# A change to a kernel

A Trainium2 kernel in raw Bass. Each change is traced through the code before it is run; then its result is given, and at the end why.

## The inputs

From the reference program:

~~~python
kernel_name = 'mk_decoder_preln_d1_seqx_r8_3a9c43'
~~~

The reference program's inputs, by name, type and shape:

~~~text
x: float32 [16, 128, 256]
ctx_2048: float32 [16, 128, 256]
L0_attn_Wq: float32 [256, 256]
L0_attn_Wk: float32 [256, 64]
L0_attn_Wv: float32 [256, 64]
L0_attn_Wo: float32 [256, 256]
L0_attn_head_scales: float32 [8]
L0_xattn_time_decay: float32 [256]
L0_xattn_time_first: float32 [256]
L0_ffn_w_gate: float32 [1024, 256]
L0_ffn_w_up: float32 [1024, 256]
L0_ffn_w_down: float32 [256, 1024]
~~~

## The kernel

This version passes the check below. Parts that the changes do not touch are left out, as marked.

~~~python
from contextlib import ExitStack
import numpy as np
import concourse.bass as bass
from concourse import mybir
F32 = mybir.dt.float32
F32R = mybir.dt.float32r
BF16 = mybir.dt.bfloat16
ALU = mybir.AluOpType
ACT = mybir.ActivationFunctionType
AX = mybir.AxisListType
P = 128
NB = 16
C = 256
KC = C // P
H, KVH, DH = 8, 2, 32
REP = H // KVH
NQK = H + KVH
QKW = NQK * DH
PW = QKW + KVH * DH
# ... lines 20 to 27 left out
NP = NB // 2
TOK = 2 * P
T1 = P + 1
NW = 2 * FF
PIECES = NB - 4
PIECE = 3 * NW // PIECES
def need(eng, sem, count):
    if count <= 0:
        return
    eng.wait_ge(sem, count)
# ... lines 38 to 41 left out
    return ap.broadcast_to(shape)
def upto(count, n):
# ... lines 44 to 57 stand in the diff
        def sb(name, shape, dt=F32):
            return ctx.enter_context(nc.sbuf_tensor(name, shape, dt))
# ... lines 60 to 63 left out
        bank = [ctx.enter_context(nc.psum_tensor(f"bank{i}", [P, 512], F32)) for i in range(2)]
        wide = ctx.enter_context(nc.psum_tensor("wide", [P, 3, 1024], F32))
        x_res = sb("x_res", [P, NB, C])
# ... lines 67 to 71 left out
        ident = sb("ident", [P, P])
# ... lines 73 to 91 left out
        w_inv = sb("w_inv", [P, PIECES])
# ... lines 93 to 115 left out
        s_tern = sem("s_tern")
# ... lines 117 to 122 left out
        with ExitStack() as ph:
# ... lines 124 to 144 left out
            st6 = ph.enter_context(nc.sbuf_tensor("a_st6", [P, NB, 6], F32))
            mv = ph.enter_context(nc.sbuf_tensor("a_mv", [P, NB, 2], F32))
            ve = ph.enter_context(nc.sbuf_tensor("a_ve", [P, NB], F32))
            rstd = ph.enter_context(nc.sbuf_tensor("a_rstd", [P, NB], F32))
# ... lines 149 to 174 left out
            num = sa("b_num", [P, KC * P])
            dnm = sa("b_dnm", [P, KC * P])
            lnb = sa("b_ln", [P, KC * P])
            invb = sa("b_inv", [P, KC * P])
# ... lines 179 to 181 left out
            inv = sa("a_inv", [P, REP * P])
# ... lines 183 to 191 left out
            yt = bank[1][:, C:2 * C]
            names = ("st6 mv ve rstd xn t1 xT proj rot qk v hi lo dq dir tq qT s mx rows mrow grow cmx cmn "
                     "rab gm gd nm es geo eg pd pn vn ln inv att wo x1").split()
            A = {n: sem(f"sa_{n}") for n in names}
            names = "carry st6 eps mv ve rstd xn kt e en ev evn se sev num dnm ln inv y yt x2".split()
# ... lines 197 to 199 left out
        qm = two("c_qm", [P, 2 * C])
# ... lines 201 to 208 left out
        yo = two("c_yo", [P, C])
# ... lines 210 to 221 left out
        fac = sb("c_fac", [P, NB])
# ... lines 223 to 231 left out
        hx = [wide[:, 0, 0:512]] + [bank[1]] * (NP - 1)
        turn_qs = [wide[:, 0, 512:1024]] + [bank[0]] * (NP - 1)
# ... lines 234 to 237 left out
        names = ("st6 eps mv mneg shift ve rstd xn t x3T hx am amc rcp qs rs fac qm qb dg ts qT srow g u z sl h bf hi lo had "
                 "am2 r2 rcp2 qs2 os qm2 t2 q2T dn yo").split()
        D = {n: sem(f"sc_{n}") for n in names}
        s_y = [sem(f"s_y{i}") for i in range(2)]
        with ExitStack() as ph:
# ... lines 243 to 247 left out
            def _(sp):
                xv = t["x"].rearrange("b t c -> t b c")
                for g in range(4):
                    sp.dma_start(x_res[:, 4 * g:4 * g + 4, :], xv[:, 4 * g:4 * g + 4, :]).then_inc(s_xin[g], 16)
                    if g == 0:
                        sp.dma_start(ident[:, :], t["ident"]).then_inc(s_idn, 16)
# ... lines 254 to 279 left out
                for u in range(2, NB):
                    load(u, u % 2)
                for u in range(NP):
                    for i in range(2):
                        sp.wait_ge(D["yo"], 2 * u + i + 1)
                        sp.dma_start(out[2 * u + i, :, :], yo[i][:, :]).then_inc(s_y[i], 16)
                for i in range(2):
                    sp.wait_ge(s_y[i], 16 * NP)
            @block.gpsimd
            def _(pool):
# ... lines 290 to 296 left out
                def normal(u, p):
                    need(pool, D["xn"], 2 * (u - 1))
                    need(pool, D["ve"], u + 1)
                    need(pool, D["mneg"], u + 1)
                    nc.gpsimd.tensor_tensor(c_rstd[p][:, :], c_ve[p][:, :], neg_half[:, 0:2], ALU.pow).then_inc(D["rstd"], 1)
                    need(pool, D["rstd"], u + 1)
                    nc.gpsimd.tensor_tensor(shift[p][:, :], mneg[p][:, :], c_rstd[p][:, :], ALU.mult).then_inc(D["shift"], 1)
                def scales(u, p):
                    need(pool, D["rs"], u + 1)
# ... lines 306 to 314 stand in the diff
                        need(pool, A["lo"], 2 * (u - 1))
                        need(pool, A["hi"], 2 * (u - 1))
                        need(pool, A["dq"], 2 * (u - 1))
                        nc.gpsimd.tensor_tensor(qk[p][:, :], rot_c[p][:, :], rot_s[p][:, :], ALU.add).then_inc(A["qk"], 1)
                    if f is not None:
                        u, p = f
                        need(pool, A["hi"], 2 * (u + 1))
                        need(pool, A["tq"], u - 1)
                        qv = split_q[p][:, :].rearrange("t (h s d) -> t h s d", h=H, s=2)
                        nc.gpsimd.tensor_tensor(
                            qv[:, :, 1, :], qk[p][:, 0:H * DH].rearrange("t (h d) -> t h d", h=H),
                            qv[:, :, 0, :].bitcast(F32), ALU.subtract).then_inc(A["lo"], 1)
                        kv = split_k[p][:, :].rearrange("t (s g r d) -> t s g r d", s=2, g=KVH, r=4)
                        nc.gpsimd.tensor_tensor(
                            kv[:, 1], spread(qk[p][:, H * DH:QKW].rearrange("t (g d) -> t g d", g=KVH), 2, 4),
                            kv[:, 0].bitcast(F32), ALU.subtract).then_inc(A["lo"], 1)
                        if u < 3:
                            deviation(u + 1)
                    if c is not None:
                        u, p = c
                        need(pool, s_vT[p], 16 * (u // 2 + 1))
                        v = vT[p][:, :, :]
                        need(pool, B["sev"], u - 1)
                        need(pool, B["e"], KC * (u + 1))
                        nc.gpsimd.tensor_tensor(seg(ev_in[p], T1)[:, :, 1:T1], seg(e_in[p], T1)[:, :, 1:T1], v,
                                                ALU.mult).then_inc(B["ev"], 1)
# ... lines 341 to 348 stand in the diff
                        need(pool, B["ve"], u + 1)
                        nc.gpsimd.tensor_tensor(brstd[p][:, :], bve[p][:, :], neg_half[:, 0:1], ALU.pow).then_inc(B["rstd"], 1)
# ... lines 351 to 356 left out
                def feed(f, m, h, b):
                    if f is not None:
                        normal(*f)
                    if m is not None:
                        low(*m, 0)
                    if m is not None:
                        low(*m, 1)
                    if f is not None:
                        scales(*f)
                    if m is not None:
# ... lines 367 to 373 stand in the diff
                act.wait_ge(s_init, 13)
                def ternary(n):
# ... lines 376 to 380 left out
                    nc.scalar.activation(w_tern_all[:, bass.ts(n, PIECE)], raw, ACT.Sign,
                                         bias=unround_c[:, :]).then_inc(s_tern, 1)
# ... lines 383 to 386 left out
                def high(u, p, j):
                    need(act, D["bf"], 2 * (4 * u + j + 1))
                    if j == 0:
                        need(act, D["had"], 2 * (u - 1))
                        need(act, A["dir"], NB)
# ... lines 392 to 401 left out
                def normed(u, p):
# ... lines 403 to 409 stand in the diff
                def turned(u, p):
                    need(act, D["t"], u + 1)
                    need(act, D["hx"], u - 1)
                    nc.scalar.copy(x3T[p][:, :], c_turn[:, :]).then_inc(D["x3T"], 1)
                def rounded(u, p):
                    need(act, D["qs"], u + 1)
                    need(act, D["qb"], u - 1)
                    for i in range(2):
                        nc.scalar.activation(qm[p][:, i * C:(i + 1) * C], hx[u][:, i * C:(i + 1) * C], ACT.Identity,
                                             scale=qs[p][:, i:i + 1], bias=round_c[:, :]).then_inc(D["qm"], 1)
                    need(act, D["qm"], 2 * (u + 1))
                    need(act, D["ts"], u - 1)
                    nc.scalar.activation(qb[p][:, :], qm[p][:, :], ACT.Identity, bias=round_m[:, :]).then_inc(D["qb"], 1)
                def channels(u, p):
                    need(act, D["ts"], u + 1)
                    need(act, D["u"], 4 * (u - 1))
# ... lines 426 to 435 stand in the diff
                        need(act, A["proj"], u - 1)
# ... lines 437 to 456 left out
                    if c is not None:
# ... lines 458 to 467 left out
                                                 bias=guard_n[:, k:k + 1]).then_inc(B["e"], 1)
# ... lines 469 to 476 stand in the diff
                        need(act, A["tq"], u - 1)
# ... lines 478 to 486 left out
                    if b is not None:
                        u, p = b
                        need(act, A["pd"], u + 1)
                        need(act, A["inv"], u - 1)
                        nc.scalar.activation(lnd[p][:, :], pv_den[:, :], ACT.Ln).then_inc(A["ln"], 1)
                        need(act, A["ln"], u + 1)
                        need(act, A["att"], u - 1)
                        nc.scalar.activation(inv[p][:, :], lnd[p][:, :], ACT.Exp, scale=-1.0).then_inc(A["inv"], 1)
                    if d is not None:
                        u, p = d
                        need(act, B["dnm"], u + 1)
                        need(act, B["inv"], u - 1)
                        nc.scalar.activation(lnb[p][:, :], dnm[p][:, :], ACT.Ln).then_inc(B["ln"], 1)
                        need(act, B["ln"], u + 1)
                        need(act, B["y"], u - 1)
                        nc.scalar.activation(invb[p][:, :], lnb[p][:, :], ACT.Exp, scale=-1.0).then_inc(B["inv"], 1)
                    if m is not None:
# ... lines 504 to 511 stand in the diff
                        need(act, A["nm"], u - 1)
# ... lines 513 to 527 left out
                def feed(f, m, h, b):
                    if m is not None:
                        silu(*m, 0)
                    if f is not None:
                        normed(*f)
                    if m is not None:
                        silu(*m, 1)
                    if m is not None:
                        high(*m, 0)
                    if f is not None:
                        turned(*f)
                    if b is not None:
                        scale2(*b, 1)
                    if m is not None:
                        high(*m, 1)
                    if m is not None:
                        silu(*m, 2)
                    if b is not None:
                        turned2(*b, 1)
                    if f is not None:
                        rounded(*f)
                    if h is not None:
                        scale2(*h, 0)
                    if m is not None:
                        high(*m, 2)
                    if m is not None:
                        silu(*m, 3)
                    if f is not None:
                        channels(*f)
                    if h is not None:
                        turned2(*h, 0)
                    if m is not None:
                        high(*m, 3)
# ... lines 561 to 567 stand in the diff
                pe.wait_ge(s_init, 13)
                pe.wait_ge(s_idn, 16)
                def gate_up(u, p, j):
                    if j == 0:
                        need(pe, D["qT"], u + 1)
                        need(pe, D["srow"], u + 1)
                        pe.wait_ge(s_tern, PIECES)
                    for w, dst, s_free, s_done in ((w_tern[0], gate, "z", "g"), (w_tern[1], up, "h", "u")):
                        need(pe, D[s_free], 4 * u + j)
                        for m in range(2):
                            blk = j + FQ * m
                            for k in range(KC):
                                mm = nc.tensor.matmul(dst[:, m * TOK:(m + 1) * TOK],
                                                      w[:, k * FF + blk * P:k * FF + blk * P + P],
                                                      q_T[p][:, k * TOK:(k + 1) * TOK], start=(k == 0), stop=(k == KC - 1))
                        mm.then_inc(D[s_done], 1)
                def hadamard(u, p, i, half):
                    need(pe, D["hi"], 4 * u + 2 * half + 2)
                    need(pe, D["lo"], 4 * u + 2 * half + 2)
                    if half == 0:
                        need(pe, B["en"], KC * NB)
                        need(pe, D["q2T"], 2 * (u - 1) + i + 1)
                    for j in (2 * half, 2 * half + 1):
                        for m in range(2):
                            for part, a in enumerate((h_hi, h_lo)):
                                mm = nc.tensor.matmul(wide[:, 1 + i, m * 512:(m + 1) * 512],
                                                      a[p][:, j + FQ * m, i * P:(i + 1) * P], had512[:, j, :],
                                                      start=(j == 0 and part == 0), stop=(j == FQ - 1 and part == 1))
                    if half == 1:
                        mm.then_inc(D["had"], 1)
                def turn2(u, p, i):
                    need(pe, D["qm2"], 2 * u + i + 1)
                    for k in range(FB):
                        mm = nc.tensor.transpose(wide[:, 1 + i, k * P:k * P + P], qm2[i][:, k * P:k * P + P], ident[:, :])
                    mm.then_inc(D["t2"], 1)
                def project_down(u, p, i):
                    need(pe, D["q2T"], 2 * u + i + 1)
                    for k in range(FB):
                        mm = nc.tensor.matmul(down[i], q2T[i][:, k * P:k * P + P], w_tern[2][:, k * C:(k + 1) * C],
                                              start=(k == 0), stop=(k == FB - 1))
                    mm.then_inc(D["dn"], 1)
                def turn_x(u, p):
                    need(pe, D["xn"], 2 * (u + 1))
                    need(pe, D["srow"], u)
                    need(pe, A["att"], NB - 2 if u == 0 else NB)
                    for k in range(KC):
                        for i in range(2):
                            at = (2 * k + i) * P
                            mm = nc.tensor.transpose(c_turn[:, at:at + P], c_xn[p][:, i, k * P:k * P + P], ident[:, :])
                    mm.then_inc(D["t"], 1)
                def transformed(u, p):
                    need(pe, D["x3T"], u + 1)
                    if u == 0:
                        pe.wait_ge(s_cst, 4)
                        need(pe, A["grow"], NB)
                    else:
# ... lines 624 to 630 stand in the diff
                                                  had256[:, k, :], start=(k == 0), stop=(k == KC - 1))
                    mm.then_inc(D["hx"], 1)
                def turned_back(u, p):
                    need(pe, D["qb"], u + 1)
                    need(pe, D["yo"], 2 * (u - 3) + 1)
                    for k in range(KC):
                        for i in range(2):
                            at = (2 * k + i) * P
                            nc.tensor.transpose(turn_q[u][:, at:at + P], qb[p][:, i * C + k * P:i * C + k * P + P], ident_b[:, :])
                    need(pe, D["dg"], u + 1)
                    nc.tensor.matmul(turn_s[u], ones[:, :], dg[p][:, :], start=True, stop=True).then_inc(D["ts"], 1)
# ... lines 642 to 648 stand in the diff
                        for half in range(2):
                            nc.tensor.matmul(scores[:, half * 512:half * 512 + 512], ident_b[:, :], mask_ts[:, :],
                                             start=True, stop=True)
                        for part in range(2):
                            for j in range(H // 2):
                                for half in range(2):
# ... lines 655 to 657 left out
                                    mm = nc.tensor.matmul(scores[:, col:col + P], qkT[p][r, j * P:j * P + P],
                                                          qkT[p][r, kc:kc + P], start=False,
                                                          stop=True, skip_group_check=True)
                        mm.then_inc(A["s"], 1)
                    if f is not None:
                        u, p = f
                        need(pe, A["xn"], u + 1)
                        need(pe, A["att"], u - 2)
# ... lines 666 to 673 stand in the diff
                        for half in range(2):
                            nc.tensor.matmul(scoresT[:, half * 512:half * 512 + 512], ident_b[:, :], mask_st[:, :],
# ... lines 676 to 684 left out
                    if m is not None:
                        u, p = m
                        need(pe, A["mx"], u + 1)
                        nc.tensor.transpose(rows[0:8, 0:P], mx[p][:, :], ident[:, :])
                        need(pe, A["dir"], u + 1)
                        nc.tensor.transpose(rows[0:8, P:2 * P], proj_d[p][:, 0:H], ident[:, :])
                        nc.tensor.transpose(rows[0:8, 2 * P:3 * P], proj_d[p][:, H:2 * H], ident[:, :]).then_inc(A["rows"], 1)
                    if f is not None:
# ... lines 693 to 696 left out
                        need(pe, A["x1"], u - 2)
                        need(pe, B["x2"], u - 4)
# ... lines 699 to 703 left out
                        for k in range(KC):
                            mm = nc.tensor.matmul(pj[:, 0:PW], xT[p][:, k * P:k * P + P], w_qkv[:, k, :],
                                                  start=(k == 0), stop=(k == KC - 1))
# ... lines 707 to 714 stand in the diff
                        need(pe, A["eg"], upto(u + 2, NB))
                        need(pe, B["en"], KC * u)
                        for k in range(KC):
                            mm = nc.tensor.transpose(kt[:, k * P:k * P + P], bxn[p][:, k * P:k * P + P], ident[:, :])
                        mm.then_inc(B["kt"], 1)
                    if m is not None:
                        u, p = m
                        need(pe, A["mrow"], 2 * (u + 1))
                        for h in range(H):
                            mm = nc.tensor.matmul(scoresT[:, h * P:h * P + P], pick_neg[:, h * P:h * P + P],
                                                  m_row[p][:, :], start=False, stop=True,
                                                  skip_group_check=True)
                        mm.then_inc(A["nm"], 1)
                    if b is not None:
# ... lines 729 to 737 left out
                        need(pe, A["x1"], u)
                        need(pe, B["x2"], u - 2)
                        for den in (True, False):
                            for q in range(2 * KVH):
# ... lines 742 to 745 left out
                                mm = nc.tensor.matmul(o, lhs, e[:, :, g * 2 * P:(g + 1) * 2 * P], start=True, stop=True)
                            mm.then_inc(A["pd" if den else "pn"], 1)
                    if m is not None:
# ... lines 749 to 757 left out
                        for g in range(2):
                            mm = nc.tensor.matmul(geo[:, g * 512:g * 512 + 512], k_row[p][:, :],
                                                  g_diag[p][:, g * 512:g * 512 + 512], start=False, stop=True,
                                                  skip_group_check=True)
                        mm.then_inc(A["geo"], 1)
                    if f is not None:
# ... lines 764 to 770 left out
                        for j, sp in enumerate([split_q[p]] * 4 + [split_k[p]] * 4):
# ... lines 772 to 779 stand in the diff
                            pe.wait_ge(s_wox, REP)
                        need(pe, A["att"], u + 1)
                        need(pe, A["ln"], u + 1)
                        for i in range(REP):
# ... lines 784 to 800 stand in the diff
                        gate_up(*m, 0)
                    if h is not None:
                        hadamard(*h, 0, 0)
                    if m is not None:
                        gate_up(*m, 1)
                    if h is not None:
                        hadamard(*h, 0, 1)
                    if f is not None:
                        turn_x(*f)
                    if m is not None:
                        gate_up(*m, 2)
                    if f is not None:
                        transformed(*f)
                    if b is not None:
                        turn2(*b, 1)
                        if f is None:
                            need(pe, D["srow"], NP)
                            need(pe, D["yo"], 2 * b[0] - 1)
                        project_down(*b, 0)
                    if h is not None:
                        hadamard(*h, 1, 0)
                    if m is not None:
                        gate_up(*m, 3)
                    if f is not None:
                        turned_back(*f)
                    if h is not None:
                        turn2(*h, 0)
                        hadamard(*h, 1, 1)
                    if b is not None:
# ... lines 830 to 836 stand in the diff
                nc.vector.memset(ones[:, :], 1.0).then_inc(s_init, 1)
# ... lines 838 to 849 left out
                def statistics(g):
                    dve.wait_ge(s_xin[g], 16)
                    for u in range(4 * g, 4 * g + 4):
                        nc.vector.bn_stats(st6[:, u, :], x_res[:, u, :]).then_inc(A["st6"], 1)
# ... lines 854 to 857 left out
                    nc.vector.tensor_scalar(ve[:, 4 * g:4 * g + 4], mv[:, 4 * g:4 * g + 4, 1], LN_EPS, None,
                                            ALU.add).then_inc(A["ve"], 1)
# ... lines 860 to 862 left out
                def gated(u, p, j):
# ... lines 864 to 871 left out
                    nc.vector.scalar_tensor_tensor(out=two_(z[j % 2][:, :]), in0=two_(gate), scalar=w_scale[:, 0:1],
                                                   in1=spread(s_row[p][:, :], 1, 2), op0=ALU.mult, op1=ALU.mult).then_inc(D["z"], 1)
                def hidden(u, p, j):
# ... lines 875 to 878 left out
                    nc.vector.tensor_tensor(hh[j % 2][:, :], up, sl[j % 2][:, :], ALU.mult).then_inc(D["h"], 1)
# ... lines 880 to 883 left out
                    nc.vector.tensor_tensor(hb[j % 2][:, 0:TOK], lo, hi, ALU.add).then_inc(D["bf"], 1)
# ... lines 885 to 891 left out
                def factors(u, p, i):
# ... lines 893 to 897 left out
                    nc.vector.tensor_scalar(r2[p][:, c], am2[p][:, c], fac[:, bass.ds(n, 1)], Q_EPS,
                                            ALU.mult, ALU.max).then_inc(D["r2"], 1)
# ... lines 900 to 902 left out
                    need(dve, D["yo"], n - 3 + 2 * i)
                    nc.vector.tensor_scalar(os_[p][:, c], r2[p][:, c], w_scale[:, 2:3], 1.0 / 127.0,
                                            ALU.mult, ALU.mult).then_inc(D["os"], 1)
                    need(dve, D["rcp2"], n + 1)
                    need(dve, D["qm2"], n - 3 + 2 * i)
                    nc.vector.scalar_tensor_tensor(out=qs2[p][:, c], in0=rcp2[p][:, c], scalar=127.0, in1=fac[:, bass.ds(n, 1)],
                                                   op0=ALU.mult, op1=ALU.mult).then_inc(D["qs2"], 1)
                def residual(u, p, i):
# ... lines 911 to 913 left out
                    nc.vector.scalar_tensor_tensor(out=yo[i][:, :], in0=down[i], scalar=os_[p][:, i:i + 1],
                                                   in1=x_res[:, 2 * u + i, :], op0=ALU.mult, op1=ALU.add).then_inc(D["yo"], 1)
                def pair_stats(u, p):
                    need(dve, B["x2"], 2 * u + 2)
                    need(dve, D["mv"], 2 * (u - 1))
                    for i in range(2):
                        nc.vector.bn_stats(c_st6[p][:, i, :], x_res[:, 2 * u + i, :]).then_inc(D["st6"], 1)
                    need(dve, D["rstd"], u - 1)
                    need(dve, D["xn"], 2 * (u - 1))
                    need(dve, D["st6"], 2 * (u + 1))
                    nc.vector.memset(c_ve[p][:, :], LN_EPS).then_inc(D["eps"], 1)
                    for i in range(2):
                        nc.vector.bn_aggr(c_mv[p][:, i, :], c_st6[p][:, i, :]).then_inc(D["mv"], 1)
                    need(dve, D["eps"], u + 1)
                    need(dve, D["mv"], 2 * (u + 1))
                    nc.vector.tensor_scalar(mneg[p][:, :], c_mv[p][:, :, 0], -1.0, None, ALU.mult).then_inc(D["mneg"], 1)
                    nc.vector.tensor_tensor(c_ve[p][:, :], c_mv[p][:, :, 1], c_ve[p][:, :], ALU.add).then_inc(D["ve"], 1)
                def pair_scale(u, p):
                    need(dve, D["hx"], u + 1)
                    need(dve, D["amc"], u - 1)
                    nc.vector.tensor_reduce(am[p][:, :], hx[u].rearrange("t (i c) -> t i c", i=2), AX.X, ALU.max,
                                            apply_absolute_value=True).then_inc(D["am"], 1)
                    need(dve, D["am"], u + 1)
                    need(dve, D["rs"], u - 1)
                    nc.vector.tensor_scalar(amc[p][:, :], am[p][:, :], Q_EPS, None, ALU.max).then_inc(D["amc"], 1)
                    need(dve, D["amc"], u + 1)
                    nc.vector.reciprocal(rcp[p][:, :], amc[p][:, :]).then_inc(D["rcp"], 1)
                    need(dve, D["rcp"], u + 1)
                    need(dve, D["qm"], 2 * (u - 1))
                    nc.vector.tensor_scalar(qs[p][:, :], rcp[p][:, :], 127.0, None, ALU.mult).then_inc(D["qs"], 1)
                    need(dve, D["dg"], u - 1)
                    need(dve, D["fac"], u - 1)
# ... lines 946 to 952 stand in the diff
                        need(dve, A["rows"], u - 1)
                        nc.vector.tensor_reduce(mx[p][:, :], scores[:, :].rearrange("t (h s) -> t h s", h=H),
                                                AX.X, ALU.max).then_inc(A["mx"], 1)
                    if c is not None:
# ... lines 957 to 959 left out
                        nc.vector.tensor_scalar(bxn[p][:, :], x_res[:, u, :], bmv[p][:, 0:1], brstd[p][:, :],
                                                ALU.subtract, ALU.mult).then_inc(B["xn"], 1)
                    if d is not None:
# ... lines 963 to 965 left out
                        nc.vector.tensor_tensor_scan(sum_e[p][:, :], decay[:, :], e_in[p][:, :], 0.0,
                                                     ALU.mult, ALU.add).then_inc(B["se"], 1)
                        need(dve, B["ev"], u + 1)
                        need(dve, B["num"], u)
                        nc.vector.tensor_tensor_scan(sum_ev[p][:, :], decay[:, :], ev_in[p][:, :], 0.0,
                                                     ALU.mult, ALU.add).then_inc(B["sev"], 1)
# ... lines 972 to 980 left out
                    if f is not None:
# ... lines 982 to 984 left out
                        nc.vector.tensor_tensor(rot_c[p][:, :], pj[:, 0:QKW], cos_t[:, :], ALU.mult).then_inc(A["rot"], 1)
                        half = lambda a: a.rearrange("t (h s d) -> t h s d", h=NQK, s=2)
                        for s in range(2):
                            nc.vector.tensor_tensor(half(rot_s[p][:, :])[:, :, s, :], half(pj[:, 0:QKW])[:, :, 1 - s, :],
                                                    half(sin_t[:, :])[:, :, s, :], ALU.mult).then_inc(A["rot"], 1)
# ... lines 990 to 997 stand in the diff
                                                     k_row[p][0:8, 0:1], ALU.min, ALU.min).then_inc(A["cmn"], 1)
                        need(dve, A["cmx"], u + 1)
                        nc.vector.tensor_tensor(ra[p][:, :], g_row[p][0:8, :], cmax[p][:, :], ALU.mult).then_inc(A["rab"], 1)
                        need(dve, A["cmn"], u + 1)
                        nc.vector.tensor_tensor(rb[p][:, :], g_row[p][0:8, :], cmin[p][:, :], ALU.mult).then_inc(A["rab"], 1)
# ... lines 1003 to 1007 left out
                        nc.vector.tensor_tensor(*diagonal(p), ALU.mult).then_inc(A["gd"], 1)
                    if d is not None:
# ... lines 1010 to 1012 left out
                        need(dve, B["ln"], u)
                        nc.vector.tensor_tensor(seg(dnm[p], P), seg(sum_e[p], T1)[:, :, 0:P], seg(e_now[p], P),
                                                ALU.add).then_inc(B["dnm"], 1)
# ... lines 1016 to 1018 left out
                        nc.vector.tensor_tensor(seg(num[p], P), seg(sum_ev[p], T1)[:, :, 0:P], seg(ev_now[p], P),
                                                ALU.add).then_inc(B["num"], 1)
                    if f is not None:
# ... lines 1022 to 1027 left out
                        nc.vector.tensor_tensor(dv[:, 0:H, :], qv[:, 0:H, 0:3], d3, ALU.mult).then_inc(A["dq"], 1)
                        nc.vector.tensor_tensor(
                            dv[:, H:2 * H, :].rearrange("t (g i) d -> t g i d", g=KVH),
                            spread(qv[:, H:NQK, 0:3], 2, REP),
                            d3.rearrange("t (g i) d -> t g i d", g=KVH), ALU.mult).then_inc(A["dq"], 1)
                        need(dve, A["dq"], 2 * (u + 1))
                        need(dve, A["rows"], u - 1)
                        nc.vector.tensor_reduce(proj_d[p][:, :], dv, AX.X, ALU.add).then_inc(A["dir"], 1)
                    if e is not None and e[0] == 2:
                        dve.wait_ge(s_wold, 4 * KVH * 16)
                        nc.vector.tensor_scalar(head_mix[0:64, :], hs_in[0:64, :], -1.0, 1.0, ALU.mult, ALU.add).then_inc(s_mix, 1)
                        nc.vector.tensor_copy(head_mix[64:P, :], hs_in[64:P, :]).then_inc(s_mix, 1)
                        dve.wait_ge(s_mix, 2)
                        for i, h in enumerate((0, 2, 1, 3)):
                            nc.vector.tensor_scalar(w_o[:, i, :], w_o_raw[:, h, :], head_mix[:, h:h + 1], None,
                                                    ALU.mult).then_inc(s_wox, 1)
                    if e is not None and e[0] == 5:
# ... lines 1045 to 1047 left out
                        every = w_rcp[:, :].unsqueeze(2).broadcast_to([P, 3, PIECES // 3])
# ... lines 1049 to 1052 left out
                    if e is not None:
# ... lines 1054 to 1057 left out
                        nc.vector.tensor_scalar(xn[p][:, :], x_res[:, u, :], mv[:, u, 0:1], rstd[:, bass.ds(u, 1)],
                                                ALU.subtract, ALU.mult).then_inc(A["xn"], 1)
                    if e is not None and e[0] == 0:
                        dve.wait_ge(s_idn, 16)
                        dve.wait_ge(s_cld, 7 * 16)
                        nc.vector.tensor_copy(ident_r[:, :], ident[:, :]).then_inc(s_cst, 1)
                        nc.vector.tensor_copy(ident_b[:, :], ident[:, :]).then_inc(s_cst, 1)
                        nc.vector.tensor_copy(pick_neg[:, :], pick_f[:, :]).then_inc(s_cst, 1)
# ... lines 1066 to 1085 stand in the diff
                        need(dve, B["yt"], u - 1)
                        nc.vector.tensor_tensor(x_res[:, u, :], x_res[:, u, :], wo_o, ALU.add).then_inc(A["x1"], 1)
                    if e is not None and e[0] == 3:
# ... lines 1089 to 1092 left out
                        nc.vector.tensor_scalar(guard_n[:, :], guard[:, :], -1.0, None, ALU.mult).then_inc(s_grd, 1)
                        nc.vector.tensor_tensor(first_g[:, :], first_in[:, :], guard[:, :], ALU.subtract).then_inc(s_grd, 1)
                        dve.wait_ge(s_dcy, 2)
                        for k in range(KC):
# ... lines 1097 to 1107 stand in the diff
                        need(dve, B["mv"], u - 1)
                        need(dve, B["carry"], u - 1)
                        nc.vector.memset(carry[p][:, :], 0.0).then_inc(B["carry"], 1)
                        nc.vector.bn_stats(bst6[p][:, :], x_res[:, u, :]).then_inc(B["st6"], 1)
# ... lines 1112 to 1118 left out
                        nc.vector.tensor_tensor(bve[p][:, :], bmv[p][:, 1:2], bve[p][:, :], ALU.add).then_inc(B["ve"], 1)
                def feed(f, m, h, b):
                    if m is not None:
                        gated(*m, 0)
                    if f is not None:
# ... lines 1124 to 1129 stand in the diff
                        factors(*b, 1)
                    if m is not None:
                        hidden(*m, 1)
                    if h is not None:
                        largest(*h, 0)
                    if m is not None:
                        gated(*m, 2)
                    if f is not None:
                        pair_scale(*f)
                    if h is not None:
                        factors(*h, 0)
                    if m is not None:
                        hidden(*m, 2)
                    if b is not None:
                        residual(*b, 0)
                    if m is not None:
                        gated(*m, 3)
                        hidden(*m, 3)
                    if h is not None:
                        largest(*h, 1)
# ... lines 1150 to 1158 stand in the diff
    f = (pos * inv[None, :]).astype(np.float32)
    cos, sin = np.cos(f).astype(np.float32), np.sin(f).astype(np.float32)
# ... lines 1161 to 1175 left out
    return {
# ... lines 1177 to 1179 left out
        "ident": np.eye(P, dtype=np.float32),
# ... lines 1181 to 1186 left out
def kernel(**inputs):
# ... lines 1188 to 1206 left out
    out = nc.dram_tensor("out", (NB, P, C), F32, kind="ExternalOutput").ap()
# ... lines 1208 to 1210 left out
~~~

## The check

Each version is built for the chip and then run in the instruction-level simulator with its race detector on. The run must end, and the outputs must be finite and agree with the reference within bounds. A version can fail by a data race, a semaphore race, a deadlock, NaN or inf, wrong values, a read of memory that it has not written, or a refusal by the build. The simulator fills memory that was never written with NaN and refuses most reads of bytes that still belong to an earlier tile.

## Change 1, to the kernel above

~~~diff
--- before.py
+++ after.py
@@ -44,14 +44,19 @@
     return min(count, n)
 def slots(r, n, stages):
     return [(r - s, (r - s) % 2) if 0 <= r - s < n else None for s in range(stages)]
-def woven(attention, pair):
+def woven(attention, pair, late=None):
     for r in range(NB + 2):
         attention(r)
     pair(1)
     attention(NB + 2)
     pair(2)
+    if late:
+        late(NB - 2)
     attention(NB + 3)
-    for r in range(3, NP + 3):
+    pair(3)
+    if late:
+        late(NB - 1)
+    for r in range(4, NP + 3):
         pair(r)
 def decoder_layer(nc, t, out):
     with ExitStack() as ctx:
@@ -306,9 +311,7 @@
                     need(pool, D["ts"], u - 1)
                     nc.gpsimd.tensor_tensor(dg[p][:, :].rearrange("t (i s) -> t i s", i=2), spread(ident[:, :], 1, 2),
                                             spread(rs[p][:, :], 2, P), ALU.mult).then_inc(D["dg"], 1)
-                def body(f, m, b, c, d, lead):
-                    if lead is not None:
-                        normal(*lead)
+                def body(f, m, b, c, d):
                     if f is not None:
                         u, p = f
                         need(pool, A["rot"], 3 * (u + 1))
@@ -341,8 +344,6 @@
                         need(pool, B["num"], u - 1)
                         need(pool, B["en"], KC * (u + 1))
                         nc.gpsimd.tensor_tensor(seg(ev_now[p], P), seg(e_now[p], P), v, ALU.mult).then_inc(B["evn"], 1)
-                    if lead is not None:
-                        scales(*lead)
                     if b is not None:
                         u, p = b
                         need(pool, B["xn"], u - 1)
@@ -367,7 +368,13 @@
                         low(*m, 2)
                     if m is not None:
                         low(*m, 3)
-                woven(lambda r: body(*slots(r, NB, 5), (0, 0) if r == NB else None), lambda r: feed(*slots(r, NP, 4)))
+                def attention(r):
+                    if r == NB + 1:
+                        scales(0, 0)
+                    body(*slots(r, NB, 5))
+                    if r == NB - 1:
+                        normal(0, 0)
+                woven(attention, lambda r: feed(*slots(r, NP, 4)))
             @block.scalar
             def _(act):
                 nc.scalar.preload_act_table_set("natural_log_exp_and_others")
@@ -403,7 +410,7 @@
                     need(act, D["shift"], u + 1)
                     need(act, D["t"], u - 1)
                     if u < 2:
-                        act.wait_ge(s_tern, PIECES - 1)
+                        act.wait_ge(s_tern, PIECES - 2 + u)
                     for i in range(2):
                         nc.scalar.activation(c_xn[p][:, i, :], x_res[:, 2 * u + i, :], ACT.Identity,
                                              scale=c_rstd[p][:, i:i + 1], bias=shift[p][:, i:i + 1]).then_inc(D["xn"], 1)
@@ -426,10 +433,7 @@
                     nc.scalar.copy(q_T[p][:, :], turn_q[u]).then_inc(D["qT"], 1)
                     need(act, D["z"], 4 * (u - 1))
                     nc.scalar.copy(s_row[p][:, :], turn_s[u]).then_inc(D["srow"], 1)
-                def body(f, m, b, c, d, lead):
-                    if lead is not None:
-                        normed(*lead)
-                        turned(*lead)
+                def body(f, m, b, c, d):
                     if f is not None:
                         u, p = f
                         need(act, A["t1"], u + 1)
@@ -469,8 +473,6 @@
                         for k in range(KC):
                             nc.scalar.activation(seg(e_now[p], P)[:, k, 1:P], kt[:, k * P + 1:k * P + P], ACT.Exp,
                                                  bias=first_g[:, k:k + 1]).then_inc(B["en"], 1)
-                    if lead is not None:
-                        rounded(*lead)
                     if f is not None:
                         u, p = f
                         need(act, A["qk"], u + 1)
@@ -504,8 +506,6 @@
                         u, p = m
                         need(act, A["geo"], u + 1)
                         nc.scalar.activation(e_g[p][:, :], geo[:, :], ACT.Exp).then_inc(A["eg"], 1)
-                    if lead is not None:
-                        channels(*lead)
                     if f is not None:
                         u, p = f
                         need(act, A["tq"], u + 1)
@@ -561,7 +561,15 @@
                 def attention(r):
                     if r >= NB + 2:
                         nc.scalar.preload_act_table_set("natural_log_exp_and_others")
-                    body(*slots(r, NB, 5), (0, 0) if r == NB else None)
+                    if r == NB:
+                        turned(0, 0)
+                    body(*slots(r, NB, 5))
+                    if r == NB - 1:
+                        normed(0, 0)
+                    if r == NB:
+                        rounded(0, 0)
+                    if r == NB + 1:
+                        channels(0, 0)
                 woven(attention, lambda r: feed(*slots(r, NP, 4)))
             @block.tensor
             def _(pe):
@@ -624,7 +632,7 @@
                         need(pe, D["qm"], 2 * u)
                         need(pe, D["yo"], 2 * (u - 3))
                         need(pe, A["x1"], NB)
-                        need(pe, B["x2"], min(NB - 3 + u, NB))
+                        need(pe, B["x2"], NB - 2 + max(0, min(u - 3, 2)))
                     for i in range(2):
                         for k in range(KC):
                             mm = nc.tensor.matmul(hx[u][:, i * C:(i + 1) * C], x3T[p][:, (2 * k + i) * P:(2 * k + i + 1) * P],
@@ -642,7 +650,17 @@
                 def idle_work(dst, n):
                     for _ in range(n):
                         nc.tensor.matmul(dst[:, 0:P], ones[:, :], ones[:, :], start=True, stop=True)
-                def body(f, m, b, c, d, lead):
+                def context_out(u, p):
+                    need(pe, B["y"], u + 1)
+                    if u >= NB - 2:
+                        need(pe, D["qm"], 2 * (u - NB + 6))
+                    need(pe, A["ln"], upto(u + 3, NB))
+                    need(pe, A["x1"], upto(u + 2, NB))
+                    need(pe, B["x2"], u)
+                    for k in range(KC):
+                        mm = nc.tensor.transpose(yt[:, k * P:k * P + P], y[p][:, k * P:k * P + P], ident[:, :])
+                    mm.then_inc(B["yt"], 1)
+                def body(f, m, b, c, d):
                     if m is not None:
                         u, p = m
                         need(pe, A["qT"], u + 1)
@@ -666,8 +684,8 @@
                         for k in range(KC):
                             mm = nc.tensor.transpose(turn[:, k * P:k * P + P], xn[p][:, k * P:k * P + P], ident[:, :])
                         mm.then_inc(A["t1"], 1)
-                    if lead is not None:
-                        turn_x(*lead)
+                    if m is not None and m[0] == NB - 1:
+                        turn_x(0, 0)
                     if m is not None:
                         u, p = m
                         need(pe, A["es"], u)
@@ -707,8 +725,6 @@
                         mm.then_inc(A["proj"], 1)
                         if u == 0:
                             idle_work(scoresT, 16)
-                    if lead is not None:
-                        transformed(*lead)
                     if c is not None:
                         u, p = c
                         need(pe, B["xn"], u + 1)
@@ -772,8 +788,8 @@
                             mm = nc.tensor.transpose(scores[:, j * P:j * P + P].bitcast(F32R),
                                                      sp[:, (j % 4) * P:(j % 4) * P + P], ident_r[:, :])
                         mm.then_inc(A["tq"], 1)
-                    if lead is not None:
-                        turned_back(*lead)
+                    if b is not None and b[0] == NB - 1:
+                        turned_back(0, 0)
                     if b is not None:
                         u, p = b
                         if u == 0:
@@ -784,17 +800,8 @@
                             mm = nc.tensor.matmul(wo_o, att[p][:, i * P:i * P + P], w_o[:, i, :],
                                                   start=(i == 0), stop=(i == REP - 1))
                         mm.then_inc(A["wo"], 1)
-                    if d is not None:
-                        u, p = d
-                        need(pe, B["y"], u + 1)
-                        if u >= NB - 2:
-                            need(pe, D["qm"], 2 * (u - NB + 4))
-                        need(pe, A["ln"], upto(u + 3, NB))
-                        need(pe, A["x1"], upto(u + 2, NB))
-                        need(pe, B["x2"], u)
-                        for k in range(KC):
-                            mm = nc.tensor.transpose(yt[:, k * P:k * P + P], y[p][:, k * P:k * P + P], ident[:, :])
-                        mm.then_inc(B["yt"], 1)
+                    if d is not None and d[0] < NB - 2:
+                        context_out(*d)
                 def feed(f, m, h, b):
                     done = NP if f is None else f[0]
                     if m is not None:
@@ -830,7 +837,15 @@
                         need(pe, D["qm"], 2 * (done if f is None else done + 1))
                         need(pe, D["yo"], 2 * b[0])
                         project_down(*b, 1)
-                woven(lambda r: body(*slots(r, NB, 5), (0, 0) if r == NB else None), lambda r: feed(*slots(r, NP, 4)))
+                def attention(r):
+                    body(*slots(r, NB, 5))
+                    if r == NB:
+                        transformed(0, 0)
+                def pair(r):
+                    if r in (4, 5):
+                        context_out(NB - 6 + r, r % 2)
+                    feed(*slots(r, NP, 4))
+                woven(attention, pair)
             @block.vector
             def _(dve):
                 nc.vector.memset(neg_half[:, :], -0.5).then_inc(s_init, 1)
@@ -946,7 +961,16 @@
                     nc.vector.tensor_scalar(rs[p][:, :], amc[p][:, :], 1.0 / 127.0, None, ALU.mult).then_inc(D["rs"], 1)
                     need(dve, D["rs"], u + 1)
                     nc.vector.tensor_scalar(fac[:, bass.ts(u, 2)], rs[p][:, :], w_scale[:, 1:2], None, ALU.mult).then_inc(D["fac"], 1)
-                def body(e, f, m, b, c, d, lead, lead_next):
+                def context_now(u, p):
+                    need(dve, B["num"], u + 1)
+                    need(dve, B["inv"], u + 1)
+                    need(dve, B["yt"], u)
+                    nc.vector.tensor_tensor(y[p][:, :], num[p][:, :], invb[p][:, :], ALU.mult).then_inc(B["y"], 1)
+                def context_add(u, p):
+                    need(dve, B["yt"], u + 1)
+                    need(dve, A["wo"], upto(u + 3, NB))
+                    nc.vector.tensor_tensor(x_res[:, u, :], x_res[:, u, :], yt, ALU.add).then_inc(B["x2"], 1)
+                def body(e, f, m, b, c, d):
                     if m is not None:
                         u, p = m
                         need(dve, A["s"], u + 1)
@@ -990,8 +1014,6 @@
                         if u == 4:
                             nc.vector.tensor_scalar(w_scale[:, :], bank[1][:, PW:PW + 3], 1.0 / (P * NW), Q_EPS,
                                                     ALU.mult, ALU.max).then_inc(s_wq, 1)
-                    if lead is not None:
-                        pair_scale(*lead)
                     if m is not None:
                         u, p = m
                         nc.vector.tensor_tensor_scan(cmin[p][:, :], k_row[p][0:8, :], k_row[p][0:8, :],
@@ -1066,20 +1088,14 @@
                     if e is not None and e[0] == 9:
                         dve.wait_ge(s_ffc, 2 * 16)
                         nc.vector.tensor_copy(had512[:, :, :].rearrange("p a b -> p (a b)"), had_f[:, :]).then_inc(s_cst, 1)
-                    if lead_next is not None:
-                        pair_stats(*lead_next)
                     if b is not None:
                         u, p = b
                         need(dve, A["pn"], u + 1)
                         need(dve, A["inv"], u + 1)
                         need(dve, A["wo"], u)
                         nc.vector.tensor_tensor(att[p][:, :], pv_num[:, :], inv[p][:, :], ALU.mult).then_inc(A["att"], 1)
-                    if d is not None:
-                        u, p = d
-                        need(dve, B["num"], u + 1)
-                        need(dve, B["inv"], u + 1)
-                        need(dve, B["yt"], u)
-                        nc.vector.tensor_tensor(y[p][:, :], num[p][:, :], invb[p][:, :], ALU.mult).then_inc(B["y"], 1)
+                    if d is not None and d[0] < NB - 2:
+                        context_now(*d)
                     if b is not None:
                         u, p = b
                         need(dve, A["wo"], u + 1)
@@ -1097,11 +1113,8 @@
                             nc.vector.tensor_scalar(decay[:, k * T1 + 1:(k + 1) * T1],
                                                     ones[:, :],
                                                     decay_e[:, k:k + 1], None, ALU.mult).then_inc(s_grd, 1)
-                    if d is not None:
-                        u, p = d
-                        need(dve, B["yt"], u + 1)
-                        need(dve, A["wo"], upto(u + 3, NB))
-                        nc.vector.tensor_tensor(x_res[:, u, :], x_res[:, u, :], yt, ALU.add).then_inc(B["x2"], 1)
+                    if d is not None and d[0] < NB - 2:
+                        context_add(*d)
                     if b is not None:
                         u, p = b
                         need(dve, A["x1"], u + 1)
@@ -1124,6 +1137,8 @@
                         pair_stats(*f)
                     if m is not None:
                         hidden(*m, 0)
+                    if f is not None and f[0] in (4, 5):
+                        context_add(NB - 6 + f[0], f[1])
                     if m is not None:
                         gated(*m, 1)
                     if b is not None:
@@ -1150,9 +1165,13 @@
                     if b is not None:
                         residual(*b, 1)
                 def attention(r):
-                    body(*slots(r + 1, NB, 6), (0, 0) if r == NB else None, (0, 0) if r == NB - 1 else None)
+                    if r == NB - 2:
+                        pair_stats(0, 0)
+                    body(*slots(r + 1, NB, 6))
+                    if r == NB:
+                        pair_scale(0, 0)
                 attention(-1)
-                woven(attention, lambda r: feed(*slots(r, NP, 4)))
+                woven(attention, lambda r: feed(*slots(r, NP, 4)), lambda u: context_now(u, u % 2))
 def constants():
     pos = np.arange(P, dtype=np.float32)[:, None]
     inv = (1.0 / np.float32(10000.0) ** (np.arange(0, DH, 2, dtype=np.float32) / np.float32(DH))).astype(np.float32)
~~~

### Trace

1. Hunks in order.
- `woven`: optional `late(NB-2)` after `pair(2)`, `late(NB-1)` after `pair(3)`; call order otherwise as before.
- Pool: `normal(0,0)` moves to the end of round 15, `scales(0,0)` to the start of round 17.
- ACT `normed`: `s_tern` wait becomes `PIECES-2+u` (10 for u=0, 11 for u=1).
- ACT: `normed(0,0)` ends round 15, `turned` starts 16, `rounded` ends 16, `channels` ends 17.
- PE `transformed`: `B["x2"]` wait becomes 14,14,14,15,16,16,16 for u=1..7.
- PE: `context_out` (writes `yt` = bank[1][:,256:512]) for u=14,15 moves to the start of `pair(4)`, `pair(5)`, with `D["qm"]` at 8 and 10. `turn_x(0,0)` stays in round 16, `transformed(0,0)` ends 16, `turned_back(0,0)` moves to 17.
- DVE: `pair_stats(0,0)`, `pair_scale(0,0)` move; `context_now(14,15)` run through `late`; `context_add(14,15)` run in feeds 4 and 5.

2. Slots. Pool, ACT, PE round r: f=r, m=r-1, b=r-2, c=r-3, d=r-4. DVE `attention(r)` uses `slots(r+1, NB, 6)`: e=r+1, f=r, m=r-1, b=r-2, c=r-3, d=r-4. Order: rounds 0..17, P1, R18, P2, R19, P3..P10. So d=13 falls in R17, d=14 in R18, d=15 in R19.

3. DVE `pair_stats(0,0)` opens R14 and needs `B["x2"] >= 2`; `context_add(1)` ran in R5. Pool `normal(0,0)` at the end of R15 needs `D["ve"]`, `D["mneg"]` at 1, both from R14. ACT `normed(0,0)` needs `D["shift"] >= 1` from that `normal`. No cycle in this chain.

4. The relaxed `s_tern` wait: does `c_xn[0]` overlap a raw piece that `ternary(10)` still reads? `c_xn[p]` is a per-parity buffer, and the wait covers pieces 0..9 for p=0 and 0..10 for p=1. The definitions of `c_xn`, `raw` and the places of the `ternary` calls are left out, so the printed lines show no fault and no proof.

5. Round 16. ACT starts it with `turned(0,0)`, needing `D["t"] >= 1` from PE `turn_x(0,0)`. That sits after the m=15 scores (`A["qT"] >= 16`, from stage f=15 in R15). `turn_x` needs `D["xn"] >= 2` (ACT end of R15) and `A["att"] >= 14` (DVE b=13, R15). All producers come before ACT's R16, so the wait is met. PE `transformed(0,0)` ends R16: `D["x3T"] >= 1` from ACT, `A["grow"] >= 16` from stage m=15 of R16. It writes wide[:,0,0:512]. DVE `pair_scale(0,0)` ends R16, then ACT `rounded(0,0)` ends R16. DVE's body of R16 needs only PE and ACT work placed ahead of these tail calls. The chain resolves.

6. Round 17. Pool `scales(0,0)` needs `D["rs"] >= 1` from DVE's end of R16. PE `turned_back(0,0)` needs `D["qb"] >= 1` and `D["dg"] >= 1`, both available; ACT `channels(0,0)` ends R17 after `D["ts"] >= 1`. It writes wide[:,0,512:1024]; which attention buffers alias that range is left out.

7. bank[1] for u=1..3. `hx[u]` covers the whole bank, `yt` included. `transformed(1)` in P1 needs `B["x2"] >= 14`: `context_add(13)` in DVE R17 has read `yt`, and `A["x1"] >= 16` is met in R17. `hx[u]` is read by `pair_scale(u)` (DVE) and `rounded(u)` (ACT); `D["qm"] >= 2(u+1)` follows `D["qs"]`, which follows the reduce through `am`, `amc`, `rcp`. Both readers are covered by `D["qm"]`.

8. `context_out(14, 0)` at the start of P4 waits `D["qm"] >= 8`, meaning `rounded(3)` finished reading `hx[3]`. It needs `B["y"] >= 15` from `late(14)` after DVE's P2, and `B["x2"] >= 14`. Then `transformed(4)` waits `B["x2"] >= 15`, from `context_add(14)` in DVE feed 4. That comes after `gated(3,0)`, `pair_stats(4)` (`B["x2"] >= 10`) and `hidden(3,0)`, which need PE `gate_up(3,0)`, placed before `transformed(4)`. No cycle. For u=15: `D["qm"] >= 10`, `B["y"] >= 16`, `B["x2"] >= 15`, and `transformed(5)` waits for 16. `pair_stats(7)` needs 16, met in feed 5.

9. Does bank[1] hold another tenant at the start of P4? `project_down(*b, 1)` waits `D["qm"] >= 2(done+1)`, the count that frees `hx`, and `transformed` waits `D["yo"] >= 2(u-3)`. These counts suggest `down[1]` lives in bank[1]; its definition is left out. In P3 b=0, so `project_down(0,1)` ends PE's P3, and `residual(0,1)` ends DVE's P3, reading `down[1]` and raising `D["yo"]` to 2. `transformed(4)` waits for exactly `D["yo"] >= 2`. PE's next instruction after `project_down(0,1)` is now `context_out(14)`, writing bank[1][:,256:512]. Its waits: `B["y"] >= 15` (raised after DVE's P2, before `residual(0,1)`), `D["qm"] >= 8`, `A["ln"]`, `A["x1"]`, `B["x2"] >= 14`. None follows `residual(0,1)`. Before the change `context_out(14/15)` ran in R18 and R19, ahead of any `project_down`, so no such wait was needed.

10. The pairing is supported twice. `turned_back(u)` writes bank[0] and waits `D["yo"] >= 2(u-3)+1`... at u=4 that is 3, `residual(1,0)` of the same feed, matching `project_down(*b,0)` earlier in that feed, so `down[0]` shares bank[0]. `transformed(u)` writes bank[1] and waits `2(u-3)`, the count of `residual(u-4,1)`. So `down[1]` shares bank[1]. The transposes then overlap DVE's read of `down[1]` in one bank on all quadrants. The Trainium skill page "PSUM — Partial Sum Buffer" states that two engines on the same bank and quadrant collide even at disjoint columns. If `down[1]` is columns 256:512 it is also a same-byte overwrite. At P5, `B["y"] >= 16` comes from `late(15)` after DVE's P3, and `residual(1,1)` at the end of DVE's P4 is again unordered with `context_out(15)`.

11. Remaining: `context_now(14)` needs `B["yt"] >= 14` (R17) and `B["inv"] >= 15` (ACT R18); `context_now(15)` needs `B["yt"] >= 15`. That count comes from `context_out(14)` at PE's start of P4, while `late(15)` follows DVE's P3. PE finishes P3 without DVE's P4, and `context_out(14)` needs `y` 15 and `qm` 8, besides the `ln`, `x1` and `x2` counts, which are met by round 17, so no deadlock. It places DVE's P4 after `context_out(14)` but does not order `residual(0,1)` before it.

12. Weighing. No wait cycle turned up in steps 3 to 8 and 11. The unguarded PE write to bank[1] against `residual(0,1)` in step 9 has no ordering edge on any schedule, provided `down[1]` is in bank[1], which the printed waits indicate. The relaxed `s_tern` wait is an earlier but unproven race of the same class. The forecast is a data race on PSUM bank[1].

Verdict before the run: it fails with a data race (chance of passing: 22 in 100).

### Result

The version failed with a data race.

~~~text
PsumBankConflict: PSUM bank conflict (core 0): DVE READ(bank1) and the earlier PE WRITE(bank1) both use PSUM bank 1, partitions 0-31, and nothing orders them: the earlier instruction is PE instruction #1411 and engine DVE is only synchronized with PE instructions through #1409.
Prior Instruction I-3839 :  PE Matmult out=[dt.float32@bank1_set+384:[[512, 128], [1, 128]]] in=[dt.float32@ident_set:[[128, 128], [1, 128]], dt.float32@b_y0_set+128:[[256, 128], [1, 128]]] start_tensor_calc=True stop_tensor_calc=True is_transpose=True tile_size=(128, 128) tile_position=(0, 0)  update:S[sb_yt]++1
Current Instruction I-6266 : DVE TensorScalarPtr wait:S[sc_dn]>=2 out=[dt.float32@c_yo1_set:[[256, 128], [1, 256]]] in=[dt.float32@bank1_set:[[512, 128], [1, 256]], dt.float32@c_os0_set+1:[[2, 128], [1, 1]], dt.float32@x_res_set+256:[[4096, 128], [1, 256]]] op0=AluOpType.mult reverse0=False op1=AluOpType.add reverse1=False apply_transpose=False is_tensor_scalar_addr=False is_scalar_tensor_tensor=True is_tensor_tensor_scan=False negate_second_output=False  update:S[sc_yo]++1
~~~

## Trying a fix

Step 9 found it: PE #1411 is the second transpose of `context_out(14, 0)`, DVE `I-6266` is `residual(0,1)`, waiting only `sc_dn>=2`. The missing wait is `D["yo"]` at 2 for u=14, and at 4 for u=15; `context_out` serves both.

~~~diff
--- before.py
+++ after.py
@@ -655,4 +655,5 @@
                     if u >= NB - 2:
                         need(pe, D["qm"], 2 * (u - NB + 6))
+                        need(pe, D["yo"], 2 * (u - NB + 3))
                     need(pe, A["ln"], upto(u + 3, NB))
                     need(pe, A["x1"], upto(u + 2, NB))
~~~

The counts 2 and 4 are raised by `residual(0,1)` and `residual(1,1)`, the last reads of `bank[1]` before each transpose group. Both end DVE feeds that need no PE work of the following pair, and `late(15)` comes after the first, so no wait cycle appears. `transformed` in the same pair already waits for the same count. The remaining risk is a race further on that this stop hid, in the left-out lines. Chance of passing: 87 in 100.

The patched version passed the check.

The run confirms that waits for `D["yo"]` at 2 and 4 close the reported pair and that no wait cycle follows; the patched version was not run on a chip. The patch cures the fault. It gives up the overlap of `residual(0, 1)` and `residual(1, 1)` with the start of PE's next pair, `gate_up` included. Calling `context_out` directly after `gate_up(*m, 0)`, with the new wait kept, would be another place, untested. After `gate_up(*m, 2)` it would deadlock: in pair 4 that call waits for `D["z"]` at 14 from `gated(3, 1)`, which DVE runs after `context_add(14)`, and that waits for `context_out(14)`. The wait for u=15 was not tested alone.

## Why change 1 failed

The deciding rule comes from the Trainium skill page "PSUM — Partial Sum Buffer": two engines on one bank and quadrant collide even at disjoint columns. A chip could raise `PSUM_COLLISION` and read wrong data (not run). Before the change the place of `context_out`'s code, in rounds 18 and 19 ahead of every `project_down`, protected these lines.

The trace in hindsight. Step 9 decided it, naming the reported pair. Step 5 goes too far in saying that DVE's body of R16 needs only PE and ACT work: its stage d=12 also waits `B["ev"] >= 13`, which Pool raises in round 15, so its conclusion stands.

Steps 9 and 10 inferred the bank of `down[1]` from wait counts, because its definition is left out. The message confirms the bank and gives columns 0:256, so the conditional same-byte overwrite in step 10 does not occur.

The second pair of step 10, `context_out(15)` against `residual(1,1)`, was not reported. The patched version orders it with the count 4.

Steps 4, 5 (`A["grow"]`) and 6 rested on left-out lines, and step 12 called the relaxed `s_tern` wait of step 4 a race, which no run showed. The patched version keeps the relaxed `s_tern` wait and the round 15 to 17 moves, which closes those doubts for the simulator only.

To carry over. When a PE write into a shared PSUM bank is moved, list the accesses of other engines to the same bank and quadrants around the new position, at any columns. Check with real counts that each is ordered against the write: either the write, or an earlier PE instruction, waits for a count that shows that access complete (raised by it, by a later compute instruction of its engine, or behind a wait for such a count; a bare trailing nop's does not), or the access itself is ordered after the write.
